# A change to a kernel

A Trainium2 kernel in Tile. Each change is traced through the code before it is run; then its result is given, and at the end why.

## The inputs

From the reference program:

~~~python
kernel_name = 'mk_decoder_preln_d2_seqx_r8_1c85c8'
~~~

The reference program's inputs, by name, type and shape:

~~~text
x: float32 [16, 128, 256]
ctx_2048: float32 [16, 128, 256]
mask_1xSxS2_ff0: float32 [1, 128, 128]
L0_attn_W_Q: float32 [16, 256, 128]
L0_attn_W_K: float32 [16, 256, 128]
L0_attn_W_V: float32 [16, 256, 128]
L0_attn_W_O: float32 [16, 128, 256]
L0_attn_b_Q: float32 [16, 128]
L0_attn_b_K: float32 [16, 128]
L0_attn_b_V: float32 [16, 128]
L0_attn_b_O: float32 [256]
L0_xattn_time_decay: float32 [256]
L0_xattn_time_first: float32 [256]
L0_ffn_router_w: float32 [16, 256]
L0_ffn_w_gate: float32 [16, 256, 176]
L0_ffn_w_up: float32 [16, 256, 176]
L0_ffn_w_down: float32 [16, 176, 256]
L0_ffn_sh_gate: float32 [256, 704]
L0_ffn_sh_up: float32 [256, 704]
L0_ffn_sh_down: float32 [704, 256]
L0_ffn_sh_gate_w: float32 [256, 1]
L1_attn_g_q: float32 [256]
L1_attn_Wq: float32 [256, 256]
L1_attn_bq: float32 [256]
L1_attn_g_kv: float32 [256]
L1_attn_Wkv: float32 [256, 512]
L1_attn_bkv: float32 [512]
L1_attn_g_head: float32 [16]
L1_attn_Wo: float32 [256, 256]
L1_attn_bo: float32 [256]
L1_xattn_Wq: float32 [256, 2048]
L1_xattn_bq: float32 [2048]
L1_xattn_Wk: float32 [256, 512]
L1_xattn_bk: float32 [512]
L1_xattn_Wv: float32 [256, 512]
L1_xattn_bv: float32 [512]
L1_xattn_Wo: float32 [2048, 256]
L1_xattn_qn_w: float32 [128]
L1_xattn_kn_w: float32 [128]
L1_ffn_w_gate: float32 [832, 256]
L1_ffn_w_up: float32 [832, 256]
L1_ffn_w_down: float32 [256, 832]
~~~

## The kernel

This version passes the check below. Parts that the changes do not touch are left out, as marked.

~~~python
import math
from contextlib import ExitStack
import concourse.bass as bass
import concourse.tile as tile
from concourse import mybir
from concourse.masks import make_identity
from concourse._compat import with_exitstack
F32 = mybir.dt.float32
BF16 = mybir.dt.bfloat16
I32 = mybir.dt.int32
AF = mybir.ActivationFunctionType
ALU = mybir.AluOpType
AX = mybir.AxisListType
PSUM = bass.MemoryType.PSUM
P = 128
B = 16
S = 128
D = 256
NK = D // P
G = 4
NG = B // G
GT = G * S
H = 16
DH = 128
HD1 = 16
NKV = 4
E = 16
TOPK = 4
IMOE = 176
CAP = B * S
ROWS = E * CAP
NTILES = B * TOPK + E - 1
ISH = 704
SHJ = (ISH + P - 1) // P
IFF = 832
FFJ = (IFF + P - 1) // P
LN_EPS = 1e-5
ATT_EPS = 1.1920928955078125e-07
RMS_EPS = 1e-6
Q_EPS = 1e-5
IGNORE = -100000.0
NEG = -1e38
MAGIC = 12582912.0
RSQ = 1.0 / math.sqrt(DH)
@with_exitstack
def decoder(ctx, tc, a, out):
    nc = tc.nc
    V, A, PE, GP = nc.vector, nc.scalar, nc.tensor, nc.gpsimd
    const = ctx.enter_context(tc.tile_pool(name="const", bufs=1))
    pools, accstack = {}, ExitStack()
    ctx.enter_context(accstack)
    def openacc():
        pools["acc"] = accstack.enter_context(tc.tile_pool(name="acc", bufs=1, space=PSUM, reuse_waits="tile"))
    openacc()
    def ps4(name, pool="main"):
        return pools[pool].tile([P, 4, P], F32, tag="ps", name=name)
    def ps1(name, pool="main"):
        return pools[pool].tile([P, 512], F32, tag="ps", name=name)
    def vector_load(name, shape, pool=const, eng=nc.scalar):
        t = pool.tile(list(shape), F32, tag=name, name=name)
        eng.dma_start(t, a[name])
        return t
    xg = [const.tile([P, G, D], F32, tag=f"x{g}", name=f"x{g}") for g in range(NG)]
    xt = [xg[b // G][:, b % G, :] for b in range(B)]
    def load_x(g, ts=(0, G)):
        lo, hi = ts
        nc.sync.dma_start(xg[g][:, lo:hi], a["x"][g * G + lo : g * G + hi].rearrange("t s d -> s t d"))
# ... lines 68 to 70 left out
    w0 = w0stack.enter_context(tc.tile_pool(name="w0", bufs=1, reuse_waits="tile"))
    wq = w0.tile([P, NK, H, DH], F32, name="wq")
    wk = w0.tile([P, NK, H, DH], F32, name="wk")
    wv = w0.tile([P, NK, H, DH], F32, name="wv")
    wo = w0.tile([P, H, D], F32, name="wo")
# ... lines 76 to 80 left out
        hs = slice(4 * r, 4 * r + 4)
# ... lines 82 to 87 left out
    ident = const.tile([P, P], F32, name="ident")
    make_identity(nc, ident)
    ident_b = const.tile([P, P], BF16, name="ident_b")
    GP.tensor_copy(ident_b, ident)
    ones = const.tile([P, P], F32, name="ones")
    V.memset(ones, 1.0)
    zeros_b = const.tile([1, 2 * D], BF16, name="zeros_b")
    V.memset(zeros_b, 0.0)
    mhalf = const.tile([P, 2 * H], F32, name="mhalf")
    GP.memset(mhalf, -0.5)
    ET, SPE = mybir.EngineType.PE, mybir.EngineType.SP
    tdecay = vector_load("L0_xattn_time_decay", [P, NK])
    tfirst = vector_load("L0_xattn_time_first", [P, NK])
    def power(v, n):
        power.last = GP.tensor_tensor(v, v, mhalf[:, :n], ALU.pow).ins
    def norm_stats(pool, g, n=G):
        st = pool.tile([P, G, 6], F32, tag="bnst", name="bnst")
        mv = pool.tile([P, G, 2], F32, tag="bnmv", name="bnmv")
        r = pool.tile([P, G], F32, tag="rstd", name="rstd")
        for t in range(G):
            V.bn_stats(st[:, t, :], xt[g * G + t])
            V.bn_aggr(mv[:, t, :], st[:, t, :])
            if (t + 1) % n == 0:
                ts = slice(t + 1 - n, t + 1)
                V.tensor_scalar_add(r[:, ts], mv[:, ts, 1], LN_EPS)
                power(r[:, ts], n)
        return mv, r
    def norm_rows(pool, g, mv, scale):
        hs = []
        for t in range(G):
            h = pool.tile([P, D], F32, tag="hrow", name="hrow", bufs=G)
            V.tensor_scalar(h, xt[g * G + t], mv[:, t, 0:1], scale[:, t : t + 1], ALU.subtract, ALU.mult)
            hs.append(h)
        return hs
    def norm_T(hs, dst, psum):
        pts = [ps4("lnT", psum) for _ in range(NK)]
        for t in range(G):
            for k in range(NK):
                PE.transpose(pts[k][:, t, :], hs[t][:, k * P : (k + 1) * P], ident)
        for k in range(NK):
            nc.any.tensor_copy(dst(k), pts[k])
    def by_tiles(hT, k):
        return hT[:, k, :].rearrange("p (t s) -> p t s", t=G)
    def rows_accumulator(name):
        acc = pools["acc"].tile([P, G, D], F32, tag="acc", name=name)
        for j in range(2):
            PE.matmul(
                acc[:, 2 * j : 2 * j + 2, :].rearrange("p t d -> p (t d)"), zeros_b[:, :P], zeros_b,
                start=True, stop=False, skip_group_check=True,
            )
        return acc
    def heads_out(acc, t, zT, w, h0, last):
        for i in range(4):
            ins = PE.matmul(
                acc[:, t, :], zT[:, i, :], w[:, h0 + i, :], start=False, stop=last and i == 3,
                skip_group_check=True,
            )
        return ins.ins
    def last_dim(v, n):
        return v.unsqueeze(len(v.shape)).to_broadcast(list(v.shape) + [n])
    def softmax(pool, sc, p):
        nmax = pool.tile([P, 4], F32, tag="nmax", name="nmax", bufs=3)
        softmax.last = V.tensor_reduce(nmax, sc, AX.X, ALU.max, negate=True).ins
        rs = pool.tile([P, 4], F32, tag="rsum", name="rsum", bufs=4)
        for i in range(4):
            A.activation(p[:, i, :], sc[:, i, :], AF.Exp, bias=nmax[:, i : i + 1], accum_out=rs[:, i : i + 1])
        return rs
    def normalised(p, rs):
        V.reciprocal(rs, rs)
        V.tensor_tensor(p, p, last_dim(rs, S), ALU.mult)
    def heads_T(pool, p):
        pt = ps4("pT")
        for i in range(4):
            PE.transpose(pt[:, i, :], p[:, i, :], ident)
        pT = pool.tile([P, 4, S], F32, tag="probT", name="probT", bufs=2)
        nc.any.tensor_copy(pT, pt)
        return pT
    def pipeline(n, stages):
        for step in range(n + max(lag for _, lag in stages)):
            for f, lag in stages:
                if 0 <= step - lag < n:
                    f(step - lag)
    NQ = H // 4
    def place(u):
        return u // (NQ * G), u // G % NQ, u % G
    SP = S + 1
    rt = ctx.enter_context(tc.tile_pool(name="rt", bufs=1, side="right", reuse_waits="tile"))
    wkvstack = ExitStack()
    wkp = wkvstack.enter_context(tc.tile_pool(name="wkv", bufs=1, side="right", reuse_waits="tile"))
    def flat(v):
        return v.rearrange("p t s -> p (t s)")
    wpad = []
    def wkv_setup():
        wneg = wkp.tile([P, NK], F32, name="wneg")
        A.activation(wneg, tdecay, AF.Exp)
        V.tensor_scalar_mul(wneg, wneg, -1.0)
        for k in range(NK):
            w = wkp.tile([P, G, SP], F32, tag=f"wpad{k}", name=f"wpad{k}")
            GP.tensor_copy(w, last_dim(wneg[:, k : k + 1], SP).to_broadcast([P, G, SP]))
            GP.memset(w[:, :, 0:1], NEG)
            wpad.append(w)
        return wneg
    behind = []
    UNIT, SMALL = 15, 3
    def take(steps, credit, unit=UNIT):
        credit += unit
        while steps and credit > 0:
            cost = next(steps[0], None)
            if cost is None:
                steps.pop(0)
            else:
                credit -= cost
        return min(credit, 0)
    def wkv(g, psum):
# ... lines 202 to 206 left out
        kp = [wkp.tile([P, G, SP], F32, tag=f"kp{k}", name=f"kp{k}") for k in range(NK)]
        yield 3
        hs = norm_rows(wkp, g, mv, rstd)
# ... lines 210 to 213 left out
        for k in range(NK):
            def padded(tag, first):
                r = wkp.tile([P, G, SP], F32, tag=tag, name=tag)
                if first is not None:
                    GP.memset(r[:, :, 0:1], first)
                return r, r[:, :, :S], r[:, :, 1:]
            def plain(tag):
                return wkp.tile([P, G, S], F32, tag=tag, name=tag)
# ... lines 222 to 271 left out
    dram = ctx.enter_context(tc.tile_pool(name="dram", bufs=1, space=bass.MemoryType.DRAM))
    hs = dram.tile([ROWS, D], F32, name="hs")
    idx = rt.tile([P, B, TOPK], I32, name="idx")
    wts = rt.tile([P, B, TOPK], F32, name="wts")
    sg = rt.tile([P, B], F32, name="sg")
    upto = rt.tile([P, B + 1, E], F32, name="upto")
    routed_T = {}
    rc = {}
    scatters = []
    def some_scatters(n, after=None):
        for f, t, k in scatters[:n]:
            with tc.issue_after(after) if after else ExitStack():
                f(t, k)
        del scatters[:n]
    def route_setup():
        rw = wkp.tile([P, NK, E + 1], F32, name="rw")
        nc.scalar.dma_start(rw, a["L0_ffn_router"].rearrange("(k p) e -> p k e", p=P))
        notfirst = wkp.tile([P, G, E], F32, name="notfirst")
        GP.memset(notfirst, 1.0)
        GP.memset(notfirst[:, :, 0:1], 0.0)
        before = wkp.tile([P, P], BF16, name="before")
# ... lines 293 to 296 left out
        ones_b = wkp.tile([P, P], BF16, name="ones_b")
        GP.memset(ones_b, 1.0)
        kth = wkp.tile([P, TOPK], F32, name="kth")
        for k in range(TOPK):
            GP.memset(kth[:, k : k + 1], float(k + 1))
        first = wkp.tile([P, E], F32, name="first")
# ... lines 303 to 305 left out
        pid = rt.tile([P, 1], F32, name="pid")
        GP.iota(pid, pattern=[[0, 1]], base=0, channel_multiplier=1, allow_small_or_imprecise_dtypes=True)
        jrow = rt.tile([P, P], F32, name="jrow")
        GP.iota(jrow, pattern=[[1, P]], base=0, channel_multiplier=0, allow_small_or_imprecise_dtypes=True)
        vals = rt.tile([P, 2, 2], F32, name="vals")
        start_ = rt.tile([P, 1], F32, name="start")
# ... lines 312 to 316 left out
        onehot = rt.tile([P, 2, E], F32, name="onehot")
        tie = rt.tile([P, 2], F32, name="tie")
# ... lines 319 to 323 left out
        zero = wkp.tile([P, 2 * D], F32, name="zero")
# ... lines 325 to 330 left out
    def route(g, psum):
# ... lines 332 to 334 left out
        def small(tag, shape, dt=F32):
            return wkp.tile(list(shape), dt, tag=tag, name=tag)
        tiles = slice(g * G, (g + 1) * G)
        mv, rstd = norm_stats(wkp, g)
        hg = rt.tile([P, G, D], F32, tag="hg", name="hg")
# ... lines 340 to 343 left out
        hT = rt.tile([P, NK, GT], F32, tag=f"hT{g}", name=f"hT{g}")
# ... lines 345 to 348 left out
        plg = pools[psum].tile([P, G, 32], F32, tag="ps", name="plg")
# ... lines 350 to 384 left out
        def count(src):
            V.tensor_tensor_scan(
                rank.rearrange("p t e -> p (t e)"), rc["notfirst"].rearrange("p t e -> p (t e)"),
                src.rearrange("p t e -> p (t e)"), 0.0, ALU.mult, ALU.add,
            )
# ... lines 390 to 407 left out
        pc = pools[psum].tile([P, 2, G, E], F32, tag="ps", name="pcnt")
# ... lines 409 to 424 left out
        def over_k(v):
            return v.unsqueeze(2).to_broadcast([P, G, TOPK, E])
# ... lines 427 to 436 left out
        def scatter(t, k):
            b = g * G + t
            ins = GP.indirect_dma_start(
                hs[:, :], bass.IndirectOffsetOnAxis(ap=idx[:, b, k : k + 1], axis=0), hg[:, t, :], None,
            ).ins
            tc.declare_no_dep(ins, group="hs", reason="no two tokens of an expert have one place")
            tc.add_to_no_dep_group("hs", ins)
# ... lines 444 to 447 left out
    def wkv_and_route(g, psum):
        yield from wkv(g, psum)
        yield from route(g, psum)
    psum0 = ExitStack()
    for name, n in (("main", 4), ("side", 2)):
        pools[name] = psum0.enter_context(tc.tile_pool(name=f"ps_{name}", bufs=n, space=PSUM, reuse_waits="tile"))
    with tc.tile_pool(name="l0", bufs=2, reuse_waits="tile") as wk0:
        hTs, qTs, kTs, live, accs, norms = {}, {}, {}, {}, {}, {}
        side, last_pool, credit = [], [], [0]
        bo_row = wk0.tile([P, D], F32, name="bo_row", bufs=1)
        def bias_rows():
            pb = ps1("pbo", "side")
            for k in range(NK):
                PE.transpose(pb[:, k * P : (k + 1) * P], bO[:, k : k + 1].to_broadcast([P, P]), ident)
            V.tensor_copy(bo_row, pb[:, :D])
        def norm0(g, part):
            if part == 0:
                norms[g] = norm_stats(wk0, g, G if g else G // 2)
            elif part == 1:
                norms[g] = norm_rows(wk0, g, *norms[g])
            else:
                hTs[g] = wk0.tile([P, NK, GT], F32, tag="hT", name="hT")
                norm_T(norms.pop(g), lambda k: by_tiles(hTs[g], k), "side")
        def add_bias(g):
            GP.tensor_tensor(xg[g], xg[g], bo_row.unsqueeze(1).to_broadcast([P, G, D]), ALU.add)
        def project(g, hq, i):
            h = 4 * hq + i
            for w, bias, dst, tag in ((wq, bQ, qTs, "qT"), (wk, bK, kTs, "kT")):
                pj = ps1("proj")
                for k in range(NK):
                    PE.matmul(pj, w[:, k, h, :], hTs[g][:, k, :], start=k == 0, stop=k == NK - 1)
                r = wk0.tile([P, GT], F32, tag=tag, name=tag, bufs=8)
                A.activation(r, pj, AF.Identity, bias=bias[:, h : h + 1])
                dst[g, hq, i] = r
        def scores(u):
# ... lines 483 to 487 left out
            sc = wk0.tile([P, 4, S], F32, tag="sc", name="sc", bufs=3)
# ... lines 489 to 499 left out
            v = wk0.tile([P, 4, DH], F32, tag="v", name="v", bufs=4)
# ... lines 501 to 503 left out
        def ahead(u):
            g, hq, t = place(u)
            if hq == NQ - 2 and t < 3 and g + 1 < NG:
                with tc.issue_after(softmax.last):
                    norm0(g + 1, t)
            if hq == 0 and t == 2:
                add_bias(g)
            if (u // G + 1) < NG * NQ:
                project(*place(u + G)[:2], t)
        def turn(u):
            p, v = live[u]
            live[u] = heads_T(wk0, p), v
        def values(u):
            g, hq, t = place(u)
            pT, v = live.pop(u)
            pz = ps4("z")
            for i in range(4):
                PE.matmul(pz[:, i, :], v[:, i, :], pT[:, i, :], start=True, stop=True)
            zT = wk0.tile([P, 4, S], F32, tag="zT", name="zT", bufs=2)
            V.tensor_tensor(zT, pz, last_dim(bV[:, 4 * hq : 4 * hq + 4], S), ALU.add)
            live[u] = zT
        def project_out(u):
            g, hq, t = place(u)
            if u + 4 >= NG * NQ * G:
                between(u + 4)
            if hq == 0 and t == 0:
                accs[g] = rows_accumulator("acc_l0")
            behind[:] = [heads_out(accs[g], t, live.pop(u), wo, 4 * hq, hq == NQ - 1)]
            if hq == NQ - 1 and t % 2 == 1:
                x = xg[g][:, t - 1 : t + 1, :]
                V.tensor_tensor(x, x, accs[g][:, t - 1 : t + 1, :], ALU.add)
                if t == G - 1:
                    side.append(wkv_and_route(g, "side" if g + 1 < NG else "main"))
        def between(u):
            some_scatters(2 if u < NG * NQ * G - 4 else 4, last_pool[0])
            with tc.issue_after(softmax.last):
                credit[0] = take(side, credit[0], 18)
# ... lines 541 to 545 left out
        with tc.manual_schedule(engines={ET}):
# ... lines 547 to 556 left out
    tps = psum1.enter_context(tc.tile_pool(name="tps", bufs=4, space=PSUM, reuse_waits="tile"))
    for name, n, bufs in (("acc", "acc1", 1), ("main", "ps1", 2)):
        pools[name] = psum2.enter_context(
            tc.tile_pool(name=n, bufs=bufs, space=PSUM, side="right", reuse_waits="tile")
        )
    qp = ctx.enter_context(tc.tile_pool(name="ternary", bufs=1, reuse_waits="tile"))
    moestack = ExitStack()
    shstack = ExitStack()
    big = ctx.enter_context(tc.tile_pool(name="big", bufs=1, reuse_waits="tile"))
    wbig = big.tile([P, NK * E * 2 * IMOE], F32, name="wbig")
    wgu = wbig.rearrange("p (k e i) -> p k e i", k=NK, e=E)
    mp = moestack.enter_context(tc.tile_pool(name="moe", bufs=3, reuse_waits="tile"))
    shp = shstack.enter_context(tc.tile_pool(name="shared", bufs=1, reuse_waits="tile"))
    wsh = shp.tile([P, 2 * NK * ISH + SHJ * D], F32, name="wsh")
# ... lines 571 to 585 left out
    HM = IMOE // 2
    wd = mp.tile([HM, E, 2, D], F32, name="wd", bufs=1)
    for j in range(2):
        nc.sync.dma_start(wd[:, :, j, :], a["L0_ffn_w_down"][:, j * HM : (j + 1) * HM, :].rearrange("e p d -> p e d"))
    acts, saccs, last_pe = {}, {}, []
    def sh_hidden(u):
# ... lines 592 to 594 left out
        pg, pu = tps.tile([P, GT], F32, tag="t", name="pg"), tps.tile([P, GT], F32, tag="t", name="pu")
# ... lines 596 to 603 left out
        s = shp.tile([P, GT], F32, tag="silu", name="silu", bufs=2)
        A.activation(s[:, :n], pg[:, :n], AF.Silu)
        act = shp.tile([P, GT], F32, tag="act", name="act", bufs=3)
        sh_hidden.last = V.tensor_tensor(act[:, :n], s[:, :n], pu[:, :n], ALU.mult).ins
        acts[u] = act
    def sh_down(u):
        g, j = divmod(u, SHJ)
        if j == 0:
            saccs[g] = rows_accumulator("acc_sh")
        acc, act = saccs[g], acts.pop(u)
        for t in range(G) if j < nfull else (0, 2, 1, 3):
            r, at = (slice(0, P), t) if j < nfull else (slice(t // 2 * HP, (t // 2 + 1) * HP), t % 2)
            ins = PE.matmul(
                acc[:, t, :], act[r, at * S : (at + 1) * S], wsd[r, j, :], start=False, stop=j == SHJ - 1,
                skip_group_check=True,
            )
        sh_down.last = ins.ins
        if j == SHJ - 1:
            for t in range(G):
                b = g * G + t
                V.scalar_tensor_tensor(xt[b], acc[:, t, :], sg[:, b : b + 1], xt[b], ALU.mult, ALU.add)
    why = "the map holds each of its candidates once"
    NB = 8
    held, where, live = {}, {}, {}
    def fetch(j):
        row = nc.values_load(
            tmapT[0:1, 1, j : j + 1], engines=[SPE], min_val=0, max_val=ROWS - P, skip_runtime_bounds_check_because=why,
        )
        where[j] = row
        hx = mp.tile([P, D], F32, tag="hx", name="hx", bufs=4)
        ins = nc.sync.dma_start(hx, hs[bass.ds(row, P), :]).ins
        tc.declare_no_dep(ins, group="stores", reason="each tile has rows of its own")
        tc.add_to_no_dep_group("fetches", ins)
        live[j] = hx
    tmapT = rt.tile([1, 2, P], I32, name="tmapT")
    def tile_map():
        per = rt.tile([P, 2, B], F32, name="per")
        for h in range(2):
            sel = mp.tile([P, B, E], F32, tag="ey", name="sel")
            V.tensor_tensor(
                sel, upto[:, 1:, :], rc["onehot"][:, h, :].unsqueeze(1).to_broadcast([P, B, E]), ALU.mult,
            )
            V.tensor_reduce(per[:, h, :], sel, AX.X, ALU.add)
        V.tensor_scalar(per, per, rc["start"], None, ALU.is_le)
        key = rt.tile([P, 2], F32, name="key")
        V.tensor_reduce(key, per, AX.X, ALU.add)
        V.scalar_tensor_tensor(key, key, 2.0 * P, rc["tie"], ALU.mult, ALU.add)
        diag = mp.tile([P, 2, P], F32, tag="hxT", name="diag")
        for h in range(2):
            V.tensor_scalar(diag[:, h, :], ident, key[:, h : h + 1], None, ALU.mult)
        yield UNIT
        pkey = ps1("pkey")
        with tc.issue_after(behind[0]):
            for h in range(2):
                PE.matmul(pkey[:, h * P : (h + 1) * P], ones, diag[:, h, :], start=True, stop=True)
        yield UNIT
        for h in range(2):
            lower = mp.tile([P, 2 * P], F32, tag="hx", name="lower", bufs=4)
            V.tensor_scalar(lower, pkey[:, : 2 * P], key[:, h : h + 1], None, ALU.is_lt)
            V.tensor_reduce(per[:, h, 0:1], lower, AX.X, ALU.add)
        for h in range(2):
            V.tensor_scalar(diag[:, h, :], rc["jrow"], per[:, h, 0:1], None, ALU.is_equal)
        yield UNIT
        pmap = ps1("pmap")
        with tc.issue_after(behind[0]):
            for j in range(2):
                for h in range(2):
                    PE.matmul(
                        pmap[0:1, j * P : (j + 1) * P], rc["vals"][:, j, h : h + 1], diag[:, h, :],
                        start=h == 0, stop=h == 1,
                    )
        V.tensor_copy(tmapT, pmap[0:1, : 2 * P].rearrange("p (j n) -> p j n", j=2))
        yield UNIT
    def map_and_first():
        yield from tile_map()
        while scatters:
            yield UNIT
        for j in range(2):
            fetch(j)
    steps = [tail, map_and_first()]
    def advance(u):
        behind[:] = last_pe
        with tc.issue_after(sh_hidden.last):
            advance.credit = take(steps, advance.credit)
        if u == 0:
            advance.power = power.last
        if u >= 2:
            some_scatters(4, advance.power)
    advance.credit = 0
    pipeline(NG * SHJ, [(sh_hidden, 0), (sh_down, 1), (advance, 0)])
    assert not steps and not scatters
    wkvstack.close()
    shstack.close()
    c1 = ctx.enter_context(tc.tile_pool(name="c1", bufs=1, side="right", reuse_waits="tile"))
    xa = ctx.enter_context(tc.tile_pool(name="xa", bufs=1, side="right", reuse_waits="tile"))
    rawstack = ExitStack()
    raw = rawstack.enter_context(tc.tile_pool(name="raw", bufs=1, side="right", reuse_waits="tile"))
    chores = []
    def load(t, src):
        chores.append(lambda: nc.sync.dma_start(t, src))
    def constant(name, shape, src=None):
        t = c1.tile(list(shape), F32, tag=name, name=name)
        load(t, a[name] if src is None else src)
        return t
    def broadcast_load(name, n):
        return constant(name, [P, n], a[name].partition_broadcast(P))
    def by_rows(name):
        return a[name].rearrange("(k p) n -> p k n", p=P)
# ... lines 712 to 725 left out
    def to_ints(dst, src, scale, lo, hi, eng):
        eng.tensor_scalar(src, src, scale, MAGIC, ALU.mult, ALU.add)
        ins = eng.tensor_scalar(src, src, MAGIC + hi, MAGIC + lo, ALU.min, ALU.max)
        A.activation(dst, src, AF.Copy, bias=-MAGIC)
        return ins.ins
    wq3 = {}
    def ternary(name, shape, loads):
        n = shape[1] * shape[2]
        got = {}
        def fetch_():
            w = got["raw"] = raw.tile([P, FFJ * D], F32, tag="raw", name="raw")
            loads(w[:, :n].rearrange("p (k n) -> p k n", k=shape[1]))
        def sums_(i):
            if i == 0:
                got["part"] = qp.tile([P, 4], F32, tag=f"{name}s", name=f"{name}s")
            with tc.issue_after(softmax.last):
                V.tensor_reduce(
                    got["part"][:, i : i + 1], got["raw"][:, i * n // 4 : (i + 1) * n // 4], AX.X, ALU.add,
                    apply_absolute_value=True,
                )
        def mean_():
            pm = ps1("wsum", "wide")
            PE.matmul(pm[:, 0:4], ones, got["part"], start=True, stop=True)
            mean = qp.tile([P, 1], F32, tag=f"{name}m", name=f"{name}m")
            V.tensor_reduce(mean, pm[:, 0:4], AX.X, ALU.add)
            V.tensor_scalar(mean, mean, 1.0 / (IFF * D), Q_EPS, ALU.mult, ALU.max)
            inv = qp.tile([P, 1], F32, tag=f"{name}i", name=f"{name}i")
            V.reciprocal(inv, mean)
            w = qp.tile(list(shape), BF16, tag=name, name=name)
            got["inv"] = inv
            wq3[name] = w, mean
        def ints_(i):
            at = slice(i * n // 4, (i + 1) * n // 4)
            to_ints(
                wq3[name][0].rearrange("p k n -> p (k n)")[:, at], got["raw"][:, at], got["inv"], -1.0, 1.0, GP,
            )
        def spaced(f, i):
            return [lambda: f(i), *nothing]
        nothing = [lambda: None]
        chores.extend([fetch_, *nothing * 9])
        for i in range(4):
# ... lines 767 to 770 left out
    def down_loads(w):
        nlast = IFF - (FFJ - 1) * P
        GP.memset(w[:, FFJ - 1, :], 0.0)
        src = a["L1_ffn_w_downT"]
        nc.sync.dma_start(w[:, : FFJ - 1, :], src[: (FFJ - 1) * P, :].rearrange("(j p) d -> p j d", p=P))
        nc.sync.dma_start(w[:nlast, FFJ - 1, :], src[(FFJ - 1) * P :, :])
    ternary("wgq", [P, NK, IFF], lambda w: nc.sync.dma_start(w, by_rows("L1_ffn_w_gateT")))
    ternary("wuq", [P, NK, IFF], lambda w: nc.sync.dma_start(w, by_rows("L1_ffn_w_upT")))
    ternary("wdq", [P, FFJ, D], down_loads)
    psum2.close()
    pools["wide"] = ctx.enter_context(tc.tile_pool(name="wide", bufs=4, space=PSUM, side="right", reuse_waits="tile"))
    def turn_in(j):
        hx = live[j]
        pt = tps.tile([P, NK, P], F32, tag="t", name="pht")
        for k in range(NK):
            PE.transpose(pt[:, k, :], hx[:, k * P : (k + 1) * P], ident)
        hT = mp.tile([P, NK, P], F32, tag="hxT", name="hxT")
        A.copy(hT, pt)
        live[j] = hT
    def inner(j):
        if j % NB == 0:
            _, vals = nc.values_load_multi_w_load_instructions(
                tmapT[0:1, 0, j : j + NB], engines=[ET], min_val=0, max_val=E - 1,
                skip_runtime_bounds_check_because=why,
            )
            for i, v in enumerate(vals):
                held[j + i] = v
        hT = live[j]
        pg = tps.tile([P, 2 * IMOE], F32, tag="t", name="pgu")
        for k in range(NK):
            PE.matmul(
                pg, hT[:, k, :], wgu[:, k, bass.ds(held[j], 1), :].rearrange("p e i -> p (e i)"),
                start=k == 0, stop=k == NK - 1,
            )
        s = mp.tile([P, IMOE], F32, tag="esilu", name="esilu", bufs=2)
        A.activation(s, pg[:, :IMOE], AF.Silu)
        act = mp.tile([P, IMOE], F32, tag="eact", name="eact")
        softmax.last = V.tensor_tensor(act, s, pg[:, IMOE:], ALU.mult).ins
        live[j] = act
    def turn_act(j):
        act = live[j]
        pt = tps.tile([P, NK, P], F32, tag="t", name="pat")
        for k in range(2):
            PE.transpose(pt[:HM, k, :], act[:, k * HM : (k + 1) * HM], ident)
        aT = mp.tile([HM, 2, P], F32, tag="eactT", name="eactT")
        V.tensor_copy(aT, pt[:HM])
        live[j] = aT
    def outer(j):
        aT = live.pop(j)
        py = tps.tile([P, D], F32, tag="t", name="pey")
        for k in range(2):
            ins = PE.matmul(
                py, aT[:, k, :], wd[:, bass.ds(held[j], 1), k, :].rearrange("p e d -> p (e d)"),
                start=k == 0, stop=k == 1,
            )
        last_pe[:] = [ins.ins]
        y = mp.tile([P, D], F32, tag="ey", name="ey")
        nc.any.tensor_copy(y, py)
        ins = nc.sync.dma_start(hs[bass.ds(where[j], P), :], y).ins
        for group in ("stores", "fetches", "gathers"):
            tc.declare_no_dep(ins, group=group, reason="each tile has rows of its own")
        tc.add_to_no_dep_group("stores", ins)
    U = B * NKV
    def flat2(v):
        return v.rearrange("p k n -> p (k n)")
    moments, rows = {}, {}
    def behind_maxima():
        return tc.issue_after(softmax.last) if softmax.last else ExitStack()
    def row_stats(b):
        st = xa.tile([P, 6], F32, tag="bnst", name="bnst", bufs=2)
        mv = xa.tile([P, 2], F32, tag="bnmv", name="bnmv", bufs=6)
        V.bn_stats(st, xt[b])
        V.bn_aggr(mv, st)
        r = xa.tile([P, 1], F32, tag="rstd", name="rstd", bufs=6)
        V.tensor_scalar_add(r, mv[:, 1:2], LN_EPS)
        power(r, 1)
        moments[b] = mv, r
    def row_norm(b):
        mv, r = moments.pop(b)
        h = xa.tile([P, D], F32, tag="hrow", name="hrow", bufs=4)
        with behind_maxima():
            V.tensor_scalar(h, xt[b], mv[:, 0:1], r, ALU.subtract, ALU.mult)
        return h
    def rows_T(h, name, hT=None):
        pt = ps1(name, "wide")
        for k in range(NK):
            PE.transpose(pt[:, k * S : (k + 1) * S], h[:, k * P : (k + 1) * P], ident)
        if hT is None:
            hT = xa.tile([P, NK, S], F32, tag=name, name=name, bufs=2)
        A.copy(flat2(hT), pt[:, :D])
        return hT
    gh = xa.tile([P, 1], F32, name="gh")
    V.memset(gh, 0.0)
    for i in range(4):
        load(gh[32 * i : 32 * i + HD1, :], a["L1_attn_g_head"])
    def scaled(w, k, g):
        with tc.issue_after(softmax.last):
            V.tensor_scalar_mul(w[:, k, :], w[:, k, :], g[:, k : k + 1])
# ... lines 869 to 871 left out
    def prepared():
        V.tensor_tensor(gh, gh, gh, ALU.mult)
        V.tensor_scalar_mul(gh, gh, 1.0 / math.sqrt(HD1))
        for i in range(4):
            V.tensor_tensor(gh, gh, ident[:, 32 * i + HD1 : 32 * i + HD1 + 1], ALU.add)
    spread, vaug = [], []
    for tag in ("hT3", "hg"):
        r = rt.tile([P, 2 * H, 32], F32, tag=tag, name="spread")
# ... lines 880 to 882 left out
    for i in range(2):
        r = xa.tile([P, H, 32], F32, tag=f"vaug{i}", name=f"vaug{i}")
# ... lines 885 to 887 left out
    def by_heads(v):
        return v.rearrange("p (h d) -> p h d", d=HD1)
    def sa_scale(c):
        mv, r = moments[c]
        ms = xa.tile([P, 1], F32, tag="ms", name="ms", bufs=2)
        with behind_maxima():
            V.tensor_scalar(ms, mv[:, 1:2], r, r, ALU.mult, ALU.mult)
        V.tensor_scalar_add(ms, ms, ATT_EPS)
        power(ms, 1)
        rows[c] = ms
    def sa_rows(c):
        with behind_maxima():
            V.tensor_tensor(moments[c][1], moments[c][1], rows[c], ALU.mult)
        rows[c] = row_norm(c)
    def sa_norm_T(c):
        hT1[c] = rows_T(rows.pop(c), "hT1")
    def sa_project(c):
        hT = hT1.pop(c)
# ... lines 906 to 909 left out
        r = xa.tile([P, 2 * D], F32, tag="qk", name="qk", bufs=2)
# ... lines 911 to 913 left out
        sq = xa.tile([P, 2 * H, HD1], F32, tag="sq1", name="sq1", bufs=1)
        A.activation(sq.rearrange("p h d -> p (h d)"), r, AF.Square)
        ss = xa.tile([P, 2 * H], F32, tag="ss1", name="ss1", bufs=2)
# ... lines 917 to 920 left out
    def turned(c, o, name):
        pt = ps4(name, "wide")
        for j in range(4):
            PE.transpose(pt[:, j, :], spread[c % 2][:, o + 4 * j : o + 4 * j + 4, :].rearrange("p h d -> p (h d)"), ident)
        return pt
    def sa_split(c):
        with tc.issue_after(softmax.late or softmax.last):
            V.tensor_tensor(
                spread[c % 2][:, :, :HD1], by_heads(qk1.pop(c)), last_dim(sums1.pop(c), HD1), ALU.mult,
            )
        pqT = turned(c, 0, "pqT")
        qT = xa.tile([P, 4, S], F32, tag="qT1", name="qT1", bufs=2)
        A.activation(qT, pqT, AF.Copy, scale=gh)
        pkT = turned(c, H, "pkT1")
        kT = xa.tile([P, 4, S], F32, tag="kT1", name="kT1", bufs=2)
        A.copy(kT, pkT)
        heads1[c] = qT, kT
    def sa_scores(c):
        qT, kT = heads1[c]
        ps = [ps4("sc1", "wide") for _ in range(4)]
        for j in range(4):
            for i in range(4):
                r = slice(32 * i, 32 * i + HD1)
                PE.matmul(ps[i][:, j, :], qT[r, j, :], kT[r, j, :], start=True, stop=True)
        nm = xa.tile([P, 4, 4], F32, tag="nm", name="nm", bufs=2)
        for i in range(4):
            V.tensor_reduce(nm[:, i, :], ps[i], AX.X, ALU.max, negate=True)
        V.tensor_copy(spread[c % 2][:, :H, HD1].rearrange("p (c i) -> p i c", i=4), nm)
    def sa_again(c):
        pq2 = turned(c, 0, "pq2T")
        q2T = xa.tile([P, 4, S], F32, tag="q2T", name="q2T")
        A.activation(q2T, pq2, AF.Copy, scale=gh)
        live1[c] = q2T
    def sa_exponents(c):
        q2T, (_, kT) = live1.pop(c), heads1.pop(c)
        ps = [ps4("scT", "wide") for _ in range(4)]
        for j in range(4):
            for i in range(4):
                r = slice(32 * i, 32 * i + 32)
                PE.matmul(ps[i][:, j, :], kT[r, j, :], q2T[r, j, :], start=True, stop=True)
        live1[c] = []
        for i in range(4):
            p = xa.tile([P, 4, S], F32, tag="probT1", name="probT1", bufs=4)
            A.activation(p, ps[i], AF.Exp)
            live1[c].append(p)
    def sa_values(c):
        ps, pz = live1.pop(c), ps4("zsT", "wide")
        for j in range(4):
            for i in range(4):
                PE.matmul(
                    pz[32 * i : 32 * i + 32, j, :], vaug[c % 2][:, 4 * j + i, :], ps[i][:, j, :],
                    start=True, stop=True,
                )
        z = xa.tile([P, 4, S], F32, tag="zsT", name="zsT")
        A.copy(z, pz)
        live1[c] = z
    def sa_back(c):
        zs, pz = live1.pop(c), ps4("zq", "wide")
        for j in range(4):
            PE.transpose(pz[:, j, :], zs[:, j, :], ident)
        heads_ = pz.rearrange("p c (i d) -> p (c i) d", d=32)
        rs = xa.tile([P, H], F32, tag="rs1", name="rs1", bufs=2)
        V.reciprocal(rs, heads_[:, :, HD1])
        z = xa.tile([P, H, HD1], F32, tag="z1", name="z1")
        V.tensor_tensor(z, heads_[:, :, :HD1], last_dim(rs, HD1), ALU.mult)
        live1[c] = z.rearrange("p h d -> p (h d)")
        GP.tensor_tensor(xt[c], xt[c], bo1, ALU.add)
    def sa_out_T(c):
        live1[c] = rows_T(live1[c], "z1T")
    def sa_out(c):
        zT = live1.pop(c)
        py = ps1("py1", "wide")
        for k in range(NK):
            PE.matmul(py[:, :D], zT[:, k, :], wo1[:, k, :], start=k == 0, stop=k == NK - 1)
        V.tensor_tensor(xt[c], xt[c], py[:, :D], ALU.add)
    early = ([(sa_out_T, 3)], [(sa_exponents, 4)], [(sa_values, 4)], [(sa_back, 4), (sa_norm_T, 6)])
    late = ([(sa_project, 5), (sa_again, 4), (sa_out, 3)], [], [], [(sa_scores, 5)])
    last = ([(row_stats, 6)], [(sa_scale, 6)], [(sa_rows, 6), (sa_split, 5)], [])
    apart = {}
    def pieces(table, u):
        b, n = divmod(u, NKV)
        for f, ahead in table[n]:
            if 0 <= b + ahead < B - apart.get(f, 0):
                f(b + ahead)
    backs = {}
    def back_rows(b, ks=range(TOPK)):
        if 0 in ks:
            backs[b] = rt.tile([P, TOPK, D], F32, tag=f"hT{b % 2}", name="back")
        r = backs[b]
        for k in ks:
            ins = GP.indirect_dma_start(
                r[:, k, :], None, hs[:, :], bass.IndirectOffsetOnAxis(ap=idx[:, b, k : k + 1], axis=0),
            ).ins
            tc.add_to_no_dep_group("gathers", ins)
    def back_sums(b):
        r = backs.pop(b)
        with tc.issue_after(softmax.last):
            for k in range(TOPK):
                V.scalar_tensor_tensor(xt[b], r[:, k, :], wts[:, b, k : k + 1], xt[b], ALU.mult, ALU.add)
    LAG, FIRST, APART = 6, 36, 2
    GATHER = TOPK + E - 1 + LAG + 2
    LEAD = 6 * NKV
    def beside(s):
        for _ in range(3):
            if s >= 1 and chores:
                chores.pop(0)()
        if s == FIRST + 4:
            assert not chores
            rawstack.close()
            prepared()
        b, r = divmod(s - GATHER, TOPK)
        if r == 0 and 0 <= b < B - 2:
            back_rows(b)
        b, r = divmod(s - GATHER - 6, TOPK)
        if r == 0 and 0 <= b < B:
            back_sums(b)
        u, r = divmod(s - FIRST, APART)
        if r == 0 and 0 <= u < LEAD:
            u -= LEAD
            for table in (early, late, last):
                pieces(table, u)
            for f, b, at in first_pieces:
                if u == at:
                    f(b)
        if s == NTILES + 2:
            load_weights()
    wkvx = wbig[:, : 2 * NK * NKV * DH].rearrange("p (w k n) -> p w k n", w=2, k=NK)
    wqx = wbig[:, 2 * NK * NKV * DH :][:, : NK * H * DH].rearrange("p (n k e) -> p n k e", n=NKV, k=NK)
    wox = wbig[:, 2 * NK * NKV * DH + NK * H * DH :][:, : H * D].rearrange("p (h e) -> p h e", h=H)
    def load_weights():
        w4 = NKV * DH
        nc.sync.dma_start(wkvx[:, 0], by_rows("L1_xattn_Wk"))
        for n in range(NKV):
            nc.sync.dma_start(wqx[:, n], by_rows("L1_xattn_Wq")[:, :, n * w4 : (n + 1) * w4])
            if n == 1:
                nc.sync.dma_start(wkvx[:, 1], by_rows("L1_xattn_Wv"))
    def load_last_weights():
        for n in range(NKV):
            nc.sync.dma_start(
                wox[:, 4 * n : 4 * n + 4, :],
                a["L1_xattn_Wo"].rearrange("(h p) n -> p h n", p=P)[:, 4 * n : 4 * n + 4, :],
            )
    hc = rt.tile([P, 2, 2, NK, S], F32, tag="hT2", name="hc")
    hTs, cTs = {}, {}
    def load_context(b):
        cTs[b] = hc[:, 0, b % 2]
        nc.sync.dma_start(cTs[b], a["ctxT"][:, b * S : (b + 1) * S].rearrange("(k p) n -> p k n", p=P))
    def norm_rows_x(b):
        rows[b] = row_norm(b)
    def norm_T_x(b):
        hTs[b] = rows_T(rows.pop(b), "hT", hc[:, 1, b % 2])
    first_pieces = [
        (load_context, 0, -10), (load_context, 1, -9), (row_stats, 0, -8), (norm_rows_x, 0, -7), (norm_T_x, 0, -6),
        (row_stats, 1, -2),
    ]
    softmax.late = None
    with tc.issue_after(sh_down.last):
        with tc.manual_schedule(engines={ET}):
            for s in range(NTILES + LAG):
                for f, lag in ((fetch, 0), (turn_in, 2), (inner, 3), (turn_act, 5), (outer, LAG)):
                    if 0 <= s - lag < NTILES and not (f is fetch and s in where):
                        f(s - lag)
# ... lines 1083 to 1086 left out
    for name, n in (("acc", 1), ("main", 3)):
        pools[name] = ctx.enter_context(tc.tile_pool(name=f"px_{name}", bufs=n, space=PSUM, reuse_waits="tile"))
    xp = ctx.enter_context(tc.tile_pool(name="x1", bufs=1, reuse_waits="tile"))
    qkw = xp.tile([P, 1], F32, name="qkw")
    V.tensor_tensor(qkw, qnw, knw, ALU.mult)
    kraw, kTs, vs, qTs, sqs, sums, rqs, live, accs = ({} for _ in range(9))
    def context_rows(b, w, name):
        pc = ps1(name, "wide")
        for k in range(NK):
            PE.matmul(pc, cTs[b][:, k, :], wkvx[:, w, k, :], start=k == 0, stop=k == NK - 1)
        return pc
    def keys(b):
        pk = context_rows(b, 0, "pk")
        kr = xp.tile([P, NKV, DH], F32, tag="kr", name="kr")
        V.tensor_tensor(flat2(kr), pk, bkx, ALU.add)
        sq = xp.tile([P, NKV, DH], F32, tag="sq", name="ksq", bufs=2)
        A.activation(sq, kr, AF.Square)
        rk = xp.tile([P, NKV], F32, tag="rk", name="rk", bufs=2)
        V.tensor_reduce(rk, sq, AX.X, ALU.add)
        keys.last = V.tensor_scalar(rk, rk, 1.0 / DH, RMS_EPS, ALU.mult, ALU.add).ins
        power(rk, NKV)
        GP.tensor_tensor(kr, kr, last_dim(rk, DH), ALU.mult)
        kraw[b] = kr
    def keys_T(b):
        kr = kraw.pop(b)
        pkT = ps4("pkT", "wide")
        for n in range(NKV):
            PE.transpose(pkT[:, n, :], kr[:, n, :], ident)
        kTs[b] = xp.tile([P, NKV, S], F32, tag="kT", name="kT", bufs=2)
        A.activation(kTs[b], pkT, AF.Copy, scale=qkw)
    def values_in(b):
        pv = context_rows(b, 1, "pv")
        vs[b] = xp.tile([P, NKV, DH], F32, tag="v", name="v", bufs=2)
        A.copy(flat2(vs[b]), pv)
    def project(u):
# ... lines 1122 to 1128 left out
        q = xp.tile([P, 4, S], F32, tag="qT", name="qT", bufs=3)
        with tc.issue_after(keys.last) if u == 0 else ExitStack():
            softmax.late = V.tensor_tensor(q, pj, last_dim(bqx[:, 4 * n : 4 * n + 4], S), ALU.add).ins
        sq = xp.tile([P, 4, S], F32, tag="sq", name="sq", bufs=2)
        A.activation(sq, q, AF.Square)
        qTs[u], sqs[u] = q, sq
    def query_sums(u):
        sq, ps = sqs.pop(u), ps1("ss")
        for i in range(4):
            PE.matmul(ps[32 * i : 32 * i + 32, :S], ones[:, :32], sq[:, i, :], start=True, stop=True)
        r = xp.tile([P, S], F32, tag="ss", name="ss", bufs=2)
        A.copy(r, ps[:, :S])
        sums[u] = ps, r
    def query_norms(u):
        ps, r = sums.pop(u)
        PE.transpose(ps[:, S : 2 * S], r, ident)
        rqs[u] = xp.tile([P, 4], F32, tag="rq", name="rq", bufs=3)
        V.tensor_scalar_add(rqs[u], ps[:, S : 2 * S].rearrange("p (i n) -> p i n", n=32)[:, :, 0], DH * RMS_EPS)
        power(rqs[u], 4)
        query_norms.last = power.last
    def scores(u):
        b, n = divmod(u, NKV)
        q, rq, psc = qTs.pop(u), rqs.pop(u), ps4("sc")
        for i in range(4):
            PE.matmul(psc[:, i, :], q[:, i, :], kTs[b][:, n, :], start=True, stop=True)
        sc = xp.tile([P, 4, S], F32, tag="sc", name="sc", bufs=3)
        for i in range(4):
            V.scalar_tensor_tensor(sc[:, i, :], psc[:, i, :], rq[:, i : i + 1], mask, ALU.mult, ALU.add)
        rs = softmax(xp, sc, sc)
        V.reciprocal(rs, rs)
        GP.tensor_tensor(sc, sc, last_dim(rs, S), ALU.mult)
        live[u] = sc
    def turn(u):
        pt = ps4("pT")
        for i in range(4):
            PE.transpose(pt[:, i, :], live[u][:, i, :], ident)
        pT = xp.tile([P, 4, S], F32, tag="probT", name="probT", bufs=2)
        nc.any.tensor_copy(pT, pt)
        live[u] = pT
    def values(u):
        b, n = divmod(u, NKV)
        pz = ps4("z")
        PE.matmul(
            pz.rearrange("p h q -> p (h q)"), vs[b][:, n, :], live[u].rearrange("p h q -> p (h q)"),
            start=True, stop=True,
        )
        zT = xp.tile([P, 4, S], F32, tag="zT", name="zT", bufs=2)
        A.activation(zT, pz, AF.Identity, bias=bvx[:, n : n + 1])
        live[u] = zT
# ... lines 1178 to 1190 left out
    def act_quant(src, n, tag, peaks=None, parts=None):
        step = xp.tile([P, 1], F32, tag=f"{tag}st", name=f"{tag}st", bufs=2)
# ... lines 1193 to 1197 left out
        sc = xp.tile([P, 1], F32, tag=f"{tag}sc", name=f"{tag}sc", bufs=2)
        V.reciprocal(sc, step)
        q = xp.tile([P, n], BF16, tag=f"{tag}q", name=f"{tag}q")
# ... lines 1201 to 1203 left out
    def transposed(q, n, tag, parts=None):
        nj = (n + P - 1) // P
        pq = pools["wide"].tile([P, nj, P], BF16, tag="ps", name=f"{tag}pT")
        qT = xp.tile([P, nj, P], BF16, tag=f"{tag}T", name=f"{tag}T")
        for lo, hi in parts or ((0, n),):
            for j in range(lo // P, (hi + P - 1) // P):
                m = min(P, n - j * P)
                PE.transpose(pq[:m, j, :], q[:, j * P : j * P + m], ident_b)
            nc.any.tensor_copy(qT[:, lo // P : hi // P, :], pq[:, lo // P : hi // P, :])
            if hi % P:
                nc.any.tensor_copy(qT[: hi % P, hi // P, :], pq[: hi % P, hi // P, :])
        return qT
    half = IFF // 2
    first, second, hidden, peaks = {}, {}, {}, {}
    def parts(b):
        return ((0, FFJ // 2 * P), (FFJ // 2 * P, IFF)) if b == B - 1 else None
    def ff_start(b):
        first[b] = act_quant(row_norm(b), D, "xq")
    def ff_first_T(b):
        xq, dx = first[b]
        hg = xp.tile([P, 1], F32, tag="hgst", name="hgst", bufs=2)
        V.tensor_scalar(hg, dx, wq3["wgq"][1], 0.5, ALU.mult, ALU.mult)
        gu = xp.tile([P, 1], F32, tag="gust", name="gust", bufs=2)
        V.tensor_scalar(gu, dx, wq3["wuq"][1], hg, ALU.mult, ALU.mult)
        first[b] = transposed(xq, D, "xq"), hg, gu
        hidden[b] = xp.tile([P, IFF], F32, tag="hh", name="hh")
    def ff_inner(b, c):
        xqT, hg, gu = first[b]
        cols = slice(c * half, (c + 1) * half)
        pg, pu = ps1("pg", "wide"), ps1("pu", "wide")
# ... lines 1234 to 1236 left out
        s = xp.tile([P, half], F32, tag="s", name="s", bufs=2)
# ... lines 1238 to 1241 left out
        if b >= B - 2:
            if c == 0:
                peaks[b] = xp.tile([P, 2], F32, tag="peaks", name="peaks", bufs=2)
# ... lines 1245 to 1249 left out
    def ff_ints(b):
        second[b] = act_quant(hidden.pop(b), IFF, "hq", peaks.get(b), parts(b))
    def ff_second_T(b):
        hq, dh = second[b]
        second[b] = transposed(hq, IFF, "hq", parts(b)), dh
    def ff_outer(b):
        hqT, dh = second.pop(b)
        py = ps1("py", "wide")
        for j in range(FFJ):
            m = min(P, IFF - j * P)
            PE.matmul(py[:, :D], hqT[:m, j, :], wq3["wdq"][0][:m, j, :], start=j == 0, stop=j == FFJ - 1)
        dd = xp.tile([P, 1], F32, tag="dd", name="dd", bufs=2)
        V.tensor_tensor(dd, dh, wq3["wdq"][1], ALU.mult)
        o = xp.tile([P, D], F32, tag="o", name="o", bufs=2)
        V.scalar_tensor_tensor(o, py[:, :D], dd, xt[b], ALU.mult, ALU.add)
        nc.sync.dma_start(out[b], o)
    def inner0(b):
        ff_inner(b, 0)
    def inner1(b):
        ff_inner(b, 1)
# ... lines 1270 to 1284 left out
    }
    def unit(f, u, step=None):
        if 0 <= u < U:
            f(u)
        for f_, n in ends.get((step, f.__name__), ()):
            f_(B - n)
# ... lines 1291 to 1294 left out
    with tc.manual_schedule(engines={ET}):
# ... lines 1296 to 1330 left out
    def columns(v, n):
        return np.ascontiguousarray(v.reshape(n, P).T)
# ... lines 1333 to 1345 left out
def kernel(**inputs):
# ... lines 1347 to 1350 left out
    args = {
        k: nc.dram_tensor(f"in_{k}_dram", v.shape, mybir.dt.from_np(v.dtype), kind="ExternalInput").ap()
        for k, v in arrays.items()
    }
    out = nc.dram_tensor("out_0_dram", (B, S, D), F32, kind="ExternalOutput").ap()
# ... lines 1356 to 1360 left out
~~~

## The check

Each version is built for the chip and then run in the instruction-level simulator with its race detector on. The run must end, and the outputs must be finite and agree with the reference within bounds. A version can fail by a data race, a semaphore race, a deadlock, NaN or inf, wrong values, a read of memory that it has not written, or a refusal by the build. The simulator fills memory that was never written with NaN and refuses most reads of bytes that still belong to an earlier tile. Tile gives a tile its slot at its first write; tiles of one tag take their slots in the order in which the code first writes them, while other ready work may be reordered; a deadlock over slots is found when the kernel is built.

## Change 1, to the kernel above

~~~diff
--- before.py
+++ after.py
@@ -636,6 +636,7 @@
         tc.add_to_no_dep_group("fetches", ins)
         live[j] = hx
     tmapT = rt.tile([1, 2, P], I32, name="tmapT")
+    nusedT = rt.tile([1, 1], I32, name="nusedT")
     def tile_map():
         per = rt.tile([P, 2, B], F32, name="per")
         for h in range(2):
@@ -647,6 +648,8 @@
         V.tensor_scalar(per, per, rc["start"], None, ALU.is_le)
         key = rt.tile([P, 2], F32, name="key")
         V.tensor_reduce(key, per, AX.X, ALU.add)
+        used = rt.tile([P, 2], F32, name="used")
+        V.tensor_scalar(used, key, float(B) - 0.5, None, ALU.is_lt)
         V.scalar_tensor_tensor(key, key, 2.0 * P, rc["tie"], ALU.mult, ALU.add)
         diag = mp.tile([P, 2, P], F32, tag="hxT", name="diag")
         for h in range(2):
@@ -672,6 +675,11 @@
                         pmap[0:1, j * P : (j + 1) * P], rc["vals"][:, j, h : h + 1], diag[:, h, :],
                         start=h == 0, stop=h == 1,
                     )
+            for h in range(2):
+                PE.matmul(
+                    pmap[0:1, 2 * P : 2 * P + 1], ones[:, 0:1], used[:, h : h + 1], start=h == 0, stop=h == 1,
+                )
+        V.tensor_copy(nusedT, pmap[0:1, 2 * P : 2 * P + 1])
         V.tensor_copy(tmapT, pmap[0:1, : 2 * P].rearrange("p (j n) -> p j n", j=2))
         yield UNIT
     def map_and_first():
@@ -782,12 +790,15 @@
     def turn_in(j):
         hx = live[j]
         pt = tps.tile([P, NK, P], F32, tag="t", name="pht")
-        for k in range(NK):
-            PE.transpose(pt[:, k, :], hx[:, k * P : (k + 1) * P], ident)
-        hT = mp.tile([P, NK, P], F32, tag="hxT", name="hxT")
-        A.copy(hT, pt)
-        live[j] = hT
-    def inner(j):
+        def products():
+            for k in range(NK):
+                PE.transpose(pt[:, k, :], hx[:, k * P : (k + 1) * P], ident)
+        def rest():
+            hT = mp.tile([P, NK, P], F32, tag="hxT", name="hxT")
+            A.copy(hT, pt)
+            live[j] = hT
+        return products, pt.rearrange("p k n -> p (k n)"), rest
+    def numbers(j):
         if j % NB == 0:
             _, vals = nc.values_load_multi_w_load_instructions(
                 tmapT[0:1, 0, j : j + NB], engines=[ET], min_val=0, max_val=E - 1,
@@ -795,41 +806,50 @@
             )
             for i, v in enumerate(vals):
                 held[j + i] = v
+    def inner(j):
         hT = live[j]
         pg = tps.tile([P, 2 * IMOE], F32, tag="t", name="pgu")
-        for k in range(NK):
-            PE.matmul(
-                pg, hT[:, k, :], wgu[:, k, bass.ds(held[j], 1), :].rearrange("p e i -> p (e i)"),
-                start=k == 0, stop=k == NK - 1,
-            )
-        s = mp.tile([P, IMOE], F32, tag="esilu", name="esilu", bufs=2)
-        A.activation(s, pg[:, :IMOE], AF.Silu)
-        act = mp.tile([P, IMOE], F32, tag="eact", name="eact")
-        softmax.last = V.tensor_tensor(act, s, pg[:, IMOE:], ALU.mult).ins
-        live[j] = act
+        def products():
+            for k in range(NK):
+                PE.matmul(
+                    pg, hT[:, k, :], wgu[:, k, bass.ds(held[j], 1), :].rearrange("p e i -> p (e i)"),
+                    start=k == 0, stop=k == NK - 1,
+                )
+        def rest():
+            s = mp.tile([P, IMOE], F32, tag="esilu", name="esilu", bufs=2)
+            A.activation(s, pg[:, :IMOE], AF.Silu)
+            act = mp.tile([P, IMOE], F32, tag="eact", name="eact")
+            softmax.last = V.tensor_tensor(act, s, pg[:, IMOE:], ALU.mult).ins
+            live[j] = act
+        return products, pg, rest
     def turn_act(j):
         act = live[j]
         pt = tps.tile([P, NK, P], F32, tag="t", name="pat")
-        for k in range(2):
-            PE.transpose(pt[:HM, k, :], act[:, k * HM : (k + 1) * HM], ident)
-        aT = mp.tile([HM, 2, P], F32, tag="eactT", name="eactT")
-        V.tensor_copy(aT, pt[:HM])
-        live[j] = aT
+        def products():
+            for k in range(2):
+                PE.transpose(pt[:HM, k, :], act[:, k * HM : (k + 1) * HM], ident)
+        def rest():
+            aT = mp.tile([HM, 2, P], F32, tag="eactT", name="eactT")
+            V.tensor_copy(aT, pt[:HM])
+            live[j] = aT
+        return products, pt[:HM].rearrange("p k n -> p (k n)"), rest
     def outer(j):
         aT = live.pop(j)
         py = tps.tile([P, D], F32, tag="t", name="pey")
-        for k in range(2):
-            ins = PE.matmul(
-                py, aT[:, k, :], wd[:, bass.ds(held[j], 1), k, :].rearrange("p e d -> p (e d)"),
-                start=k == 0, stop=k == 1,
-            )
-        last_pe[:] = [ins.ins]
-        y = mp.tile([P, D], F32, tag="ey", name="ey")
-        nc.any.tensor_copy(y, py)
-        ins = nc.sync.dma_start(hs[bass.ds(where[j], P), :], y).ins
-        for group in ("stores", "fetches", "gathers"):
-            tc.declare_no_dep(ins, group=group, reason="each tile has rows of its own")
-        tc.add_to_no_dep_group("stores", ins)
+        def products():
+            for k in range(2):
+                ins = PE.matmul(
+                    py, aT[:, k, :], wd[:, bass.ds(held[j], 1), k, :].rearrange("p e d -> p (e d)"),
+                    start=k == 0, stop=k == 1,
+                )
+        def rest():
+            y = mp.tile([P, D], F32, tag="ey", name="ey")
+            nc.any.tensor_copy(y, py)
+            ins = nc.sync.dma_start(hs[bass.ds(where[j], P), :], y).ins
+            for group in ("stores", "fetches", "gathers"):
+                tc.declare_no_dep(ins, group=group, reason="each tile has rows of its own")
+            tc.add_to_no_dep_group("stores", ins)
+        return products, py, rest
     U = B * NKV
     def flat2(v):
         return v.rearrange("p k n -> p (k n)")
@@ -1018,6 +1038,7 @@
             for k in range(TOPK):
                 V.scalar_tensor_tensor(xt[b], r[:, k, :], wts[:, b, k : k + 1], xt[b], ALU.mult, ALU.add)
     LAG, FIRST, APART = 6, 36, 2
+    SURE = B * TOPK + LAG
     GATHER = TOPK + E - 1 + LAG + 2
     LEAD = 6 * NKV
     def beside(s):
@@ -1077,9 +1098,28 @@
     with tc.issue_after(sh_down.last):
         with tc.manual_schedule(engines={ET}):
             for s in range(NTILES + LAG):
-                for f, lag in ((fetch, 0), (turn_in, 2), (inner, 3), (turn_act, 5), (outer, LAG)):
-                    if 0 <= s - lag < NTILES and not (f is fetch and s in where):
-                        f(s - lag)
+                if s < NTILES and s not in where:
+                    fetch(s)
+                if 0 <= s - 3 < NTILES:
+                    numbers(s - 3)
+                if s == SURE:
+                    nused = nc.values_load(
+                        nusedT[0:1, 0:1], engines=[ET], min_val=SURE - LAG, max_val=NTILES,
+                        skip_runtime_bounds_check_because=why,
+                    )
+                stages = [
+                    f(s - lag) for f, lag in ((turn_in, 2), (inner, 3), (turn_act, 5), (outer, LAG))
+                    if 0 <= s - lag < NTILES
+                ]
+                with tc.If(nused > s - LAG) if s >= SURE else ExitStack() as some:
+                    for products, _, _ in stages:
+                        products()
+                if s >= SURE:
+                    with some.Else():
+                        for _, t, _ in stages:
+                            PE.matmul(t, zeros_b[:, : t.shape[0]], zeros_b[:, : t.shape[1]], start=True, stop=True)
+                for _, _, rest in stages:
+                    rest()
                 beside(s)
             load_last_weights()
     moestack.close()
~~~

### Trace

1. The hunks in order.
- `nusedT`: new [1,1] I32 tile in `rt`.
- `used`: new [P,2] F32 tile in `rt`, written from `key` before `key` is scaled.
- `tile_map`: a third matmul group into `pmap[0:1, 256:257]`, and a VectorE copy to `nusedT`.
- `turn_in`, `inner`, `turn_act`, `outer`: each is split into `products` (TensorE, PSUM tag "t" in `tps`, bufs 4) and `rest`. The register loads move to `numbers`. `last_pe[:] = ...` leaves `outer`.
- `SURE = B * TOPK + LAG` = 70.
- Main loop: `nused` is loaded on PE at s = 70. From there the products sit in `tc.If`, and zero matmuls sit in `Else`.

2. Does `used` see the unscaled count? `V.tensor_reduce(key, ...)` writes it, `V.tensor_scalar(used, key, 15.5, ...)` reads it, and the `scalar_tensor_tensor` then overwrites it. All three touch one tile that Tile tracks, so the read comes before the overwrite. `key` counts the b for which `upto[b+1] <= start`, a number from 0 to 16. It is 16 exactly when the expert's final total does not reach the candidate's start, so `used` is 1 for a candidate that holds tokens.

3. Does the new group damage `pmap`? The bank has 512 columns. The groups use columns 0:128, 128:256 and 256:257, each as `start` then accumulate, one after another. The Trainium skill, "PSUM — Partial Sum Buffer", states that a first matmul clears the written-bits of the bank and not the data, and that matmuls complete in program order. The third `start` therefore comes after both earlier groups have closed, and their data stays. The operands are fp32, K = 128, M = 1, N = 1. The two copies run on one engine and read disjoint written columns.

4. Is `nused` within 64..79, and are used tiles first in the map? There are 256 candidates, which is 16 experts × 16 tiles (CAP/128 = 16). The token places number 2048 × 4 = 8192, so the sum of ceil(n_e/128) is at least 64. It is at most 64 + 15 = 79 = NTILES. The sort key is `key*256 + tie` and the rank counts lower keys, so candidates with count 16 rank last. Map positions 0..nused−1 are the used tiles. The lines defining `start`, `tie` and `onehot` are left out.

5. Does the condition skip a needed product? At step s the stages work on tiles s−2, s−3, s−5 and s−6, and the oldest is s−6.
- s = 70: the test is `nused > 64`. The Else branch means nused = 64, and tiles 68, 67, 65, 64 are all unused.
- s = 76, nused = 70: Else, with tiles 74, 73, 71, 70 unused. At s = 75 the If ran `outer(69)`, the last used tile.
- s = 84: only `outer(78)` remains. `nused > 78` holds only when tile 78 is used.
The test is monotone in s, so a used tile j has all four stages at s ≤ j+6 < nused+6, inside If. No used tile is skipped.

6. Are the Else operands legal? `zeros_b` is [1, 512] BF16, written by `V.memset(zeros_b, 0.0)` at the start. The targets are `pht` [128,256], `pgu` [128,352], `pat[:HM]` [88,256] and `pey` [128,256]. All widths are ≤ 512 and each tile has its own bank. With K = 1 every matmul writes exactly the region that `rest` reads: `pt`, `pg[:, :IMOE]`, `pg[:, IMOE:]`, `pt[:HM]`, `py`. No unwritten PSUM is read on either path. Silu of 0 is finite, and `y` = 0 is stored to `hs[where[j]]`, the rows of an unused candidate that no `idx` entry names.

7. Do the stages still pick up the right `live` entry? At step s the list calls `turn_in(s-2)`, `inner(s-3)`, `turn_act(s-5)` and `outer(s-6)` on four different keys. `inner(s-3)` reads `live[s-3]`, set by the `rest` of `turn_in` in step s−1. `turn_act(s-5)` reads the `act` from step s−2, and `outer(s-6)` reads the `aT` from step s−1. Each closure binds its own `hx`, `hT`, `act` or `aT`.

8. Can the four PSUM slots deadlock? An If block is scheduled as one unit, so step s needs four "t" slots at once, and `tps` has 4. They free when the `rest` readers of step s−1 finish, and those are written before the block. The `rest` readers, and `fetch` for "hx", need SBUF slots, among them:
- "hxT" (3): `hT(j)` is written in step j+2 and read by PE in step j+3, so two are live.
- "eact" (3): written in step j+3, read in step j+5. The write of `act(j+3)` at step j+6 reuses the slot of `act(j)`, which was read at j+5.
- "eactT" (3): one step of life.
- "ey" (3): freed by the store DMA.
- "hx" (4): `fetch(s)` needs the slot of `hx(s-4)`, last read in step s−2.
Every wait points to an earlier block, so no cycle shows. The work in `beside` uses "wide" and not `tps`.

9. Are reads inside a skipped branch ordered? `hx`, `hT`, `act` and `aT` are read only in If. On the Else path PE issues fewer instructions, and the later overwrites of those slots, as well as `load_weights()` at s = 81 writing `wbig` over `wgu`, wait on readers that did not run. The last `wgu` reader is `inner(78)` at s = 81, written before `beside(81)`. These semaphores are Tile's own, generated for the If/Else pair, and the change adds no hand-written wait or `declare_no_dep`. How the builder balances the branches, and whether it accepts a tile first written inside both branches, the Trainium skill does not say.

10. Registers. `nused` is loaded with `engines=[ET]` and both branches hold only TensorE instructions. `numbers(s-3)` runs outside the block, so the loads at j = 64 (s = 67) and j = 72 (s = 75) execute on both paths. At j = 72 it reads `tmapT[0, 0, 72:80]`, inside 128. `held[j]` is set before `products` is traced. The live PE registers from these loads are at most two batches of 8 plus one. `nusedT` is written in `tile_map`, which finishes before `assert not steps`.

11. The removed `last_pe[:]`. Its printed reader is `advance`, traced before `outer` is ever called. It fed only `issue_after`, a NoSync ordering edge, so no data wait goes with it. Any use in left-out lines cannot be seen.

12. Weighing. No printed line gives wrong values, an unwritten read or a slot cycle. The remaining risks are possible and not certain, and all concern the builder's handling of the conditional block. A build refusal would come first, then a slot deadlock with all four banks claimed at once, then a semaphore imbalance between the branches. The riskiest new access is the read of PSUM by `rest` after a skipped If. The `Else` line `PE.matmul(t, zeros_b[:, : t.shape[0]], zeros_b[:, : t.shape[1]], start=True, stop=True)` closes it. The version is expected to pass.

Verdict before the run: it passes the check (chance of passing: 62 in 100).

### Result

The version passed the check. It also gave the right result on a Trainium2 chip.

## Why change 1 passed

A near version read memory that it had not written, or went out of bounds:

~~~text
RuntimeError: Attempt to read data for psum tensor pat_8549 (id: 861) accessed memory that's potentially conflicting with
  - pat_8493 (line 827, id: 853)
~~~

From that version to this one:

~~~diff
--- before.py
+++ after.py
@@ -798,5 +798,5 @@
             A.copy(hT, pt)
             live[j] = hT
-        return products, rest
+        return products, pt.rearrange("p k n -> p (k n)"), rest
     def numbers(j):
         if j % NB == 0:
@@ -822,5 +822,5 @@
             softmax.last = V.tensor_tensor(act, s, pg[:, IMOE:], ALU.mult).ins
             live[j] = act
-        return products, rest
+        return products, pg, rest
     def turn_act(j):
         act = live[j]
@@ -833,5 +833,5 @@
             V.tensor_copy(aT, pt[:HM])
             live[j] = aT
-        return products, rest
+        return products, pt[:HM].rearrange("p k n -> p (k n)"), rest
     def outer(j):
         aT = live.pop(j)
@@ -850,5 +850,5 @@
                 tc.declare_no_dep(ins, group=group, reason="each tile has rows of its own")
             tc.add_to_no_dep_group("stores", ins)
-        return products, rest
+        return products, py, rest
     U = B * NKV
     def flat2(v):
@@ -1112,8 +1112,12 @@
                     if 0 <= s - lag < NTILES
                 ]
-                with tc.If(nused > s - LAG) if s >= SURE else ExitStack():
-                    for products, _ in stages:
+                with tc.If(nused > s - LAG) if s >= SURE else ExitStack() as some:
+                    for products, _, _ in stages:
                         products()
-                for _, rest in stages:
+                if s >= SURE:
+                    with some.Else():
+                        for _, t, _ in stages:
+                            PE.matmul(t, zeros_b[:, : t.shape[0]], zeros_b[:, : t.shape[1]], start=True, stop=True)
+                for _, _, rest in stages:
                     rest()
                 beside(s)
~~~

The place most exposed is the group of steps from `SURE` = 70 on, where `products()` sits inside `tc.If(nused > s - LAG)` while `rest()` runs on every path. When the test is false, the four PSUM tiles of tag "t" get no write from `products`, yet `rest` still reads them. The rule comes from the check and the message: most reads of bytes that still belong to an earlier tile are refused.

The `Else` branch keeps this right: `PE.matmul(t, zeros_b[:, : t.shape[0]], zeros_b[:, : t.shape[1]], start=True, stop=True)` writes exactly what `rest` reads, with widths 256, 352, 256 and 256, and 88 partitions for `pt[:HM]`.

The near version had the `If` without the `Else`. Its message names a read of `pat_8549` conflicting with `pat_8493`, two tiles named "pat", likely the same slot used by `turn_act` at an earlier step. The reader is likely `V.tensor_copy(aT, pt[:HM])` after a skipped block. That read stands in the passing kernel too, where unconditional transposes write `pt[:HM]` first, and in this version the `Else` target `pt[:HM].rearrange("p k n -> p (k n)")` covers it. On a chip the stale bytes would likely reach only rows of unused tiles (not run).

The trace in hindsight. Step 6 decided it, and step 12 named the `Else` matmul as the closing line, which the near version confirms. Step 4 rested on the left-out definitions of `start`, `tie` and `onehot`, and step 6's claim that no `idx` entry names the zeroed rows rested on left-out parts of `route`. Step 11 could not see uses of `last_pe` in left-out lines. The result settles the doubts of steps 9 and 12: the build accepts the `If`/`Else` under `manual_schedule`, four slots at once do not deadlock, and no race was reported. The near version's message suggests that these inputs skip at least one block.

To carry over. When producers of a tile move inside `tc.If` and its readers stay outside, check that the other branch writes every partition and column those readers take, tile by tile.
